# A change to a kernel

A Trainium2 kernel in raw Bass. Each change is traced through the code before it is run; then its result is given, and at the end why.

## The inputs

From the reference program:

~~~python
kernel_name = 'mk_adaln_ffn_d1_seqx_r4_c95fc1'
~~~

The reference program's inputs, by name, type and shape:

~~~text
x: float32 [32, 64, 1024]
itok_B_8_3872: int32 [32]
L0_cond_log_dt: float32 [64]
L0_cond_C: float32 [64, 64, 2]
L0_cond_log_A_real: float32 [64, 64]
L0_cond_A_imag: float32 [64, 64]
L0_cond_D: float32 [64]
L0_ffn_gate_qweight: int32 [128, 2752]
L0_ffn_gate_scales: float16 [8, 2752]
L0_ffn_gate_zeros: int32 [8, 344]
L0_ffn_up_qweight: int32 [128, 2752]
L0_ffn_up_scales: float16 [8, 2752]
L0_ffn_up_zeros: int32 [8, 344]
L0_ffn_down_qweight: int32 [344, 1024]
L0_ffn_down_scales: float16 [22, 1024]
L0_ffn_down_zeros: int32 [22, 128]
~~~

## The kernel

This version passes the check below. Parts that the changes do not touch are left out, as marked.

~~~python
from contextlib import ExitStack
import numpy as np
import concourse.bass as bass
from concourse import mybir
F32 = mybir.dt.float32
F32R = mybir.dt.float32r
F16 = mybir.dt.float16
BF16 = mybir.dt.bfloat16
I32 = mybir.dt.int32
U16 = mybir.dt.uint16
ALU = mybir.AluOpType
ACT = mybir.ActivationFunctionType
P = 128
B, H, L = 32, 64, 1024
NS = 64
HID, INTER, PACK, GROUP = 1024, 2752, 8, 128
# ... lines 17 to 23 stand in the diff
HALF = TOK // 2
HALF_G = NG // 2
KPAD = L + P
# ... lines 27 to 39 left out
MAGIC = float(1.5 * 2 ** 23)
TWO_PI = 2 * np.pi
PI1 = 6.28125
PI2 = float(np.float32(int((TWO_PI - PI1) * 2 ** 21) / 2 ** 21))
PI3 = float(np.float32(TWO_PI - PI1 - PI2))
# ... lines 45 to 47 left out
PI_BELOW = float(np.nextafter(np.float32(np.pi), np.float32(0)))
C_B, C_A, C_LCOL = 0, 32, 64
C_OFF, C_OFF_T, C_NHPI = 72, 73, 76
C_N = 80
def const_table():
    t = np.zeros((P, C_N), np.float32)
    t[:, C_B:C_B + 32] = np.arange(32)[::-1]
    t[:, C_A:C_A + 32] = 32 * np.arange(32)[::-1]
    t[:, C_LCOL:C_LCOL + KT] = P * np.arange(KT)[None, :] + np.arange(P)[::-1, None]
    real = np.arange(P) < NS
    t[:, C_OFF] = np.where(real, np.pi / 2, 0)
    t[:, C_OFF_T] = np.where(real, 0.25, 0)
    t[:, C_NHPI] = -np.pi / 2
    return t
# ... lines 62 to 67 stand in the diff
    def __init__(self, sem):
        self.sem, self.n = sem, 0
    def inc(self, ins):
        ins.then_inc(self.sem, 1)
        self.n += 1
    def value(self):
        return self.n
# ... lines 75 to 104 left out
def build_program(nc, x, itok, log_dt, C, log_A, A_imag, D, gq, gs, gz, uq, us, uz, dq, ds, dz,
# ... lines 106 to 110 left out
    with ExitStack() as ctx:
        def sb(name, shape, dt=F32):
            return ctx.enter_context(nc.sbuf_tensor(name, shape, dt))
        def sem(name):
            return ctx.enter_context(nc.semaphore(name))
        pair = [ctx.enter_context(nc.psum_tensor(f"pair{i}", [P, 2, 512], F32)) for i in range(4)]
        bank = [pair[i // 2][:, i % 2, :] for i in range(8)]
# ... lines 118 to 124 left out
        shifts = sb("shifts", [P, 2], I32)
        ident16 = sb("ident16", [P, P], F16)
        ident = sb("ident", [P, P])
        warm = sb("warm", [P, 1])
        with ExitStack() as over:
            def sbo(name, shape, dt=F32):
                return over.enter_context(nc.sbuf_tensor(name, shape, dt))
            u_all = sbo("u_all", [P, NG, KT, P])
            toep = sbo("toep", [P, TRING, L])
            size, theta, turns, arg = (sbo(n, [P, 16, 64]) for n in ("size", "theta", "turns", "arg"))
            right, left = theta[:, :, 0:32], theta[:, :, 32:64]
            cosine = turns[:, :, 0:32]
            k_sb = sbo("k_sb", [32, 16, 32])
            par = sbo("par", [P, 4, H])
            zero = sbo("zero", [H, P])
            with ExitStack() as early:
                def sbe(name, shape, dt=F32):
                    return early.enter_context(nc.sbuf_tensor(name, shape, dt))
                logs = sbe("logs", [H, 1 + NS])
                exps = sbe("exps", [H, 1 + NS])
                power = sbe("power", [H, 1 + NS])
                power_i = sbe("power_i", [H, 1 + NS], I32)
                rest = sbe("rest", [H, 1 + NS])
# ... lines 148 to 156 stand in the diff
            s_turn = sbo("s_turn", [P, 3, ROWS])
            s_rows = sbo("s_rows", [P, 3, 2, P], F16)
            s_full = sbo("s_full", [P, 3, 2, P])
# ... lines 160 to 163 left out
            tab = sbo("tab", [P, C_N])
# ... lines 165 to 184 left out
        ai_loaded, c_loaded, d_loaded = sem("ai_loaded"), sem("c_loaded"), sem("d_loaded")
        tab_in, ident_in_sb, lens_in = sem("tab_in"), sem("ident_in_sb"), sem("lens_in")
        x_loaded = [sem(f"x_loaded{i}") for i in range(NG)]
        logs_in, u_all_ready = sem("logs_in"), sem("u_all_ready")
# ... lines 189 to 195 stand in the diff
        u_turned, conv_mm, y_ready = sem("u_turned"), sem("conv_mm"), sem("y_ready")
        x1_cast, x1_split = sem("x1_cast"), sem("x1_split")
        rows_clear, rows_in, s_ready, s_turned = sem("rows_clear"), sem("rows_in"), sem("s_ready"), sem("s_turned")
# ... lines 199 to 205 stand in the diff
        q_loaded = [sem(f"q_loaded{i}") for i in range(QRING)]
        q_shifted, centered = sem("q_shifted"), sem("centered")
        gate_mm, gate_scaled, up_mm, up_scaled = sem("gate_mm"), sem("gate_scaled"), sem("up_mm"), sem("up_scaled")
        first_up_scaled = sem("first_up_scaled")
        narrow_first = sem("narrow_first")
        mid_done, midh_done, midl_done = sem("mid_done"), sem("midh_done"), sem("midl_done")
        down_mm, down_taken = sem("down_mm"), sem("down_taken")
        high_staged, high_stored, low_ready = sem("high_staged"), sem("high_stored"), sem("low_ready")
        high_in = [sem(f"high_in{i}") for i in range(KT)]
        o16_done = sem("o16_done")
        x_fin_in = [sem(f"x_fin_in{i}") for i in range(8)]
        last_mid, last_high, last_low = sem("last_mid"), sem("last_high"), sem("last_low")
        last_mm, last_taken = sem("last_mm"), sem("last_taken")
        last_scaled, last_summed = sem("last_scaled"), sem("last_summed")
        sum_mm, sum_copied = sem("sum_mm"), sem("sum_copied")
        last_turned, last_added = sem("last_turned"), sem("last_added")
        out_ready, out_stored = sem("out_ready"), [sem(f"out_stored{i}") for i in range(4)]
# ... lines 223 to 239 left out
        def x_rows(g):
            return bass.AP(x.tensor, g * (HG * L), [[H * L, B], [L, HG], [1, L]])
        def x_in(g):
            return u_all[:, g].rearrange("p c r -> p (c r)")
        def x_slot(hf, tt):
            if hf == 1 and tt >= 4:
                return q_in[tt - 4][:].rearrange("p g n -> p (g n)").bitcast(F32)
            return x_fin[:, tt % 4, :]
# ... lines 248 to 266 stand in the diff
                h0, n = CHUNKS[c]
                sp.wait_ge(k_sb_ready, c + 1)
                dst = bass.AP(kpad.tensor, h0 * KPAD, [[32, 32], [KPAD, n], [1, 32]])
                sp.dma_start(dst, k_sb[:, 0:n, :]).then_inc(k_stored, 16)
                sp.wait_ge(k_stored, 16 * (c + 1))
            def load_toeplitz(g):
                for hh in range(HG):
                    slot = HG * (g % 2) + hh
                    if g >= 2:
                        sp.wait_ge(conv_mm, (g - 2) * HG + hh + 1)
                    src = bass.AP(kpad.tensor, (g * HG + hh) * KPAD, [[1, P], [1, L]])
                    sp.dma_start(toep[:, slot, :], src).then_inc(t_loaded[slot], 16)
            def load_rows():
                sp.wait_ge(rows_clear, 2)
                for m, s in ((0, gs), (1, us)):
                    sp.dma_start(s_rows[:, m, 0, :],
                                 bass.AP(s.tensor, 0, [[P, 16], [INTER, G], [1, P]])).then_inc(rows_in, 16)
                    sp.dma_start(s_rows[0:5 * G, m, 1, :],
                                 bass.AP(s.tensor, 16 * P, [[P, 5], [INTER, G], [1, P]])).then_inc(rows_in, 16)
                    sp.dma_start(s_rows[5 * G:6 * G, 0, 1, M_TAIL * m:M_TAIL * m + M_TAIL],
                                 bass.AP(s.tensor, TAIL * P, [[INTER, G], [1, M_TAIL]])).then_inc(rows_in, 16)
                sp.dma_start(s_rows[:, 2, 0, :], bass.AP(ds.tensor, 0, [[P, P], [1, P]])).then_inc(rows_in, 16)
                sp.dma_start(s_rows[0:ROWS - P, 2, 1, :],
                             bass.AP(ds.tensor, P * P, [[P, ROWS - P], [1, P]])).then_inc(rows_in, 16)
                zw, row = P // PACK, INTER // PACK
                for m, z in ((0, gz), (1, uz)):
                    sp.dma_start(z_rows[:, m, 0, :],
                                 bass.AP(z.tensor, 0, [[zw, 16], [row, G], [1, zw]])).then_inc(rows_in, 16)
                    sp.dma_start(z_rows[0:5 * G, m, 1, :],
                                 bass.AP(z.tensor, 16 * zw, [[zw, 5], [row, G], [1, zw]])).then_inc(rows_in, 16)
                    sp.dma_start(z_rows[5 * G:6 * G, 0, 1, zw // 2 * m:zw // 2 * m + zw // 2],
                                 bass.AP(z.tensor, TAIL * zw, [[row, G], [1, zw // 2]])).then_inc(rows_in, 16)
# ... lines 299 to 310 stand in the diff
                    sp.dma_start(rows_back[e * TAIL:e * TAIL + TAIL, 15 - r],
                                 bass.AP(q.tensor, r * INTER, [[P, TAIL], [16 * INTER, G], [1, P]])
                                 ).then_inc(rows_back_in, 16)
                    sp.dma_start(rows_back[2 * TAIL, 15 - r, :, M_TAIL * e:M_TAIL * e + M_TAIL],
                                 bass.AP(q.tensor, r * INTER + P * TAIL, [[16 * INTER, G], [1, M_TAIL]])
                                 ).then_inc(rows_back_in, 16)
            def load_weights(m, tau):
# ... lines 318 to 333 left out
                else:
                    tile_at = 2 * TAIL if t == TAIL else "gu".index(m) * TAIL + t
                    sp.dma_start(q_in[slot][:].rearrange("p g n -> p (g n)"),
                                 bass.AP(rows_back.tensor, tile_at * 16 * G * P, [[G * P, 16], [0, PACK], [1, G * P]])
                                 ).then_inc(q_loaded[slot], 16)
                sp.dma_start(z_in[slot][:].rearrange("p g n -> p (g n)"),
                             bass.AP(zscr.tensor, ("gud".index(m) * ROWS + G * t) * P, [[0, P], [1, G * P]])
                             ).then_inc(q_loaded[slot], 16)
# ... lines 342 to 347 stand in the diff
                    sp.wait_ge(k_mm, NCH)
                    sp.wait_ge(x1_split, HALF_G)
# ... lines 350 to 362 left out
            def load_x(hf, tt):
                sp.dma_start(x_slot(hf, tt), x_rows(hf * HALF_G + tt)).then_inc(x_fin_in[tt if hf else tt % 4], 16)
# ... lines 365 to 415 left out
        def _(pool):
            pool.memset(d_row[:], 0.0).then_inc(d_clear, 1)
            pool.memset(zero[:], 0.0).then_inc(const_ready, 1)
            pool.memset(s_rows[:], 1.0).then_inc(rows_clear, 1)
# ... lines 420 to 425 stand in the diff
                pool.tensor_tensor(low_1[:, :, here], y_nat[:, g % 2], high[:, :, here].bitcast(F32), ALU.subtract
                                   ).then_inc(x1_split, 1)
            def split_mid(tau):
# ... lines 429 to 436 left out
                pool.tensor_tensor(low, whole, mid_h[0:n, tau % 2].bitcast(F32), ALU.subtract).then_inc(midl_done, 1)
                if is_tail(tau):
                    pool.wait_ge(midl_done, tau + 1)
            def split_second(kt):
                if kt:
                    pool.wait_ge(high_stored, 16 * kt)
                else:
                    pool.wait_ge(y_ready, 2 * NG)
# ... lines 445 to 463 left out
            for tb in range(2):
                here = slice(512 * tb, 512 * tb + 512)
                pool.wait_ge(last_high, tb + 1)
                pool.tensor_tensor(mid_h[M_TAIL:P, LAST % 2, here], sil[0:M_TAIL, tb],
                                   mid_h[0:M_TAIL, LAST % 2, here].bitcast(F32), ALU.subtract).then_inc(last_low, 1)
                pool.wait_ge(last_low, tb + 1)
            for e in BY_POOL:
                tb, hid = divmod(e, NH)
                here = slice(512 * tb, 512 * tb + 512)
                pool.wait_ge(last_scaled, pool_before(e) + 1)
                pool.wait_ge(down_taken, down_at(LAST - 1, hid) + 1)
# ... lines 475 to 534 stand in the diff
                for tb in range(2):
                    act.wait_ge(gate_mm, 2 * (G * tau + g) + tb + 1)
# ... lines 537 to 585 left out
        def _(dve):
            step = Count(dve_step)
            def do(*steps):
                for ins in steps:
                    step.inc(ins)
                dve.wait_ge(dve_step, step.value())
            def col(i):
                return tab[:, i:i + 1]
            dve.wait_ge(logs_in, 32)
            def times(out_, a_, b_):
                return dve.tensor_tensor(out_, a_, b_, ALU.mult)
            def fma(out_, a_, c, b_):
                return dve.scalar_tensor_tensor(out=out_, in0=a_, scalar=c, in1=b_, op0=ALU.mult, op1=ALU.add)
            def series(p, r):
                yield dve.tensor_scalar(p, r, 1 / 5040.0, None, ALU.mult)
                for c in (1 / 720.0, 1 / 120.0, 1 / 24.0, 1 / 6.0, 0.5, 1.0):
                    yield dve.scalar_tensor_tensor(out=p, in0=p, scalar=c, in1=r, op0=ALU.add, op1=ALU.mult)
            do(dve.tensor_scalar(logs[:], logs[:], -87.0, 88.0, ALU.max, ALU.min))
            do(dve.tensor_scalar(power[:], logs[:], 1 / LN2, None, ALU.mult))
            do(dve.tensor_scalar(power[:], power[:], MAGIC, MAGIC, ALU.add, ALU.subtract))
            do(fma(rest[:], power[:], -LN2_1, logs[:]), dve.tensor_scalar(power_i[:], power[:], 127.0, None, ALU.add))
            do(fma(rest[:], power[:], -LN2_2, rest[:]),
               dve.tensor_scalar(power_i[:], power_i[:], 23, None, ALU.logical_shift_left))
            for ins in series(exps[:], rest[:]):
                do(ins)
# ... lines 611 to 678 stand in the diff
                do(fma(a, tu, -PI2, a))
                do(fma(a, tu, -PI3, a))
# ... lines 681 to 697 stand in the diff
                if c > 0:
                    dve.wait_ge(k_stored, c * 16)
                do(dve.tensor_copy(k_sb[:, 0:n], k_ps[0:32, 0:32 * n].rearrange("p (h b) -> p h b", h=n)))
                d_piece = bass.AP(d_row[:].tensor, h0, [[H, 32], [1, n], [1, 1]])
                dve.tensor_tensor(k_sb[:, 0:n, 31:32], k_sb[:, 0:n, 31:32], d_piece, ALU.add).then_inc(k_sb_ready, 1)
            def take_conv(g):
                if 2 <= g < HALF_G:
                    dve.wait_ge(x1_split, g - 1)
                for k in range(2):
                    here = 0 if g < HALF_G else P * (g - HALF_G)
                    rows = y_nat[:, g % 2] if g < HALF_G else y2[:]
                    dve.wait_ge(conv_mm, g * HG + 2 * k + 2)
                    dve.tensor_tensor(
# ... lines 711 to 713 left out
                        ALU.mult).then_inc(y_ready, 1)
            def unpack_rows():
# ... lines 716 to 718 left out
                for a in range(4):
                    ins = dve.tensor_scalar(raw.rearrange("p (w a) -> p w a", a=4)[:, :, a], words, 4 * a, 15,
# ... lines 721 to 726 left out
                dve.tensor_tensor(s_full[:, 0:2], s_rows[:, 0:2], s_none[:], ALU.add).then_inc(s_ready, 1)
# ... lines 728 to 783 left out
            def take_down(tau, hid):
                hf, t = divmod(tau, NT)
                at = down_at(tau, hid)
# ... lines 787 to 793 left out
                else:
                    dve.wait_ge(down_taken, down_at(tau - 1, hid) + 1)
                    dve.scalar_tensor_tensor(out=acc[:, hid, :], in0=ps, scalar=scale, in1=acc[:, hid, :],
                                             op0=ALU.mult, op1=ALU.add).then_inc(down_taken, 1)
            def multiply_last(tb):
                n0, r0 = P - M_TAIL, G * TAIL + G - 1
                dve.wait_ge(gate_scaled, 2 * G * TILES - 1 + tb)
                dve.scalar_tensor_tensor(out=sil[0:M_TAIL, tb], in0=gate_ps[n0:P, tb], scalar=ratio[n0:P, 0, r0:r0 + 1],
                                         in1=sil[n0:P, tb], op0=ALU.mult, op1=ALU.mult).then_inc(last_mid, 1)
            def take_last(e):
                tb, hid = divmod(e, NH)
                here = slice(512 * tb, 512 * tb + 512)
                dve.wait_ge(last_mm, e + 1)
                dve.wait_ge(down_taken, down_at(LAST - 1, hid) + 1)
                dve.scalar_tensor_tensor(out=o16[:, hid, here], in0=last_ps(e),
                                         scalar=s_down[:, NH * TAIL + hid:NH * TAIL + hid + 1], in1=acc[:, hid, here],
                                         op0=ALU.mult, op1=ALU.add).then_inc(last_taken, 1)
            def finish_last(tt):
# ... lines 812 to 814 left out
                dve.tensor_tensor(to, last_turn_ps(tt), to, ALU.add).then_inc(last_added, 1)
            def finish(j):
                at = turn_at(j)
                dve.wait_ge(down_mm, at + 1)
                for i in range(2):
                    tt = 2 * j + i
                    dve.wait_ge(x_fin_in[tt % 4], 16 * (tt // 4 + 1))
                    to = x_slot(0, tt)
# ... lines 823 to 840 stand in the diff
                    take_kernel(chunk_begun_at(g - 2))
                take_conv(g)
# ... lines 843 to 849 stand in the diff
                    unpack_rows()
                if g == 7:
                    take_scales()
                if g == 13:
                    dve.wait_ge(shifts_in, 16)
# ... lines 855 to 857 left out
            for tau in range(TILES):
                for g in range(G):
# ... lines 860 to 875 left out
                    if tau == 0:
                        if g < G - 1:
                            scale_first_up(g)
                        if g < 6:
                            m, at = (("d", 0), ("g", 1), ("u", 1))[g // 2]
# ... lines 881 to 911 left out
                finish_last(tt)
        @block.tensor
# ... lines 914 to 957 stand in the diff
                    for d in range(KT):
                        mm = pe.matmul(
                            conv_ps[half_][k][:, base + B * d:base + 256],
                            toep[:, slot, P * (KT - 1 - d):P * (KT - d)],
                            u_all[:, g, 0:KT - d, B * hh:B * hh + B],
                            start=(d == 0), stop=(d == KT - 1))
                    mm.then_inc(conv_mm, 1)
            def turn_scales():
                pe.wait_ge(s_ready, 2)
                pe.wait_ge(u_all_ready, 2 * NG)
                for m in range(3):
                    to = s_ps[m // 2][:, 256 * (m % 2):256 * (m % 2) + ROWS]
                    pe.transpose(to[:, 0:P], s_full[:, m, 0, :], ident[:])
# ... lines 971 to 983 stand in the diff
                hf, t = divmod(tau, NT)
                if g == 0:
# ... lines 986 to 992 left out
                for tb in range(2):
# ... lines 994 to 997 left out
                    for part, rows in enumerate(parts_of(tau)):
                        mm = pe.matmul(gate_ps[:, tb, :], w["g"][tau % 2][:, g, :],
                                       rows[:, g, 512 * tb:512 * tb + 512],
                                       start=g == 0 and part == 0, stop=part == 1, skip_group_check=g > 0)
                    mm.then_inc(gate_mm, 1)
            def up(tau, g):
                if g == 0:
# ... lines 1005 to 1007 left out
                    if tau == 0:
                        pe.wait_ge(y_ready, 2 * NG - 2)
                for tb in range(2):
# ... lines 1011 to 1016 left out
                    for part, rows in enumerate(parts_of(tau)):
                        mm = pe.matmul(up_ps(tau)[:, tb, :], w["u"][full_before(tau) % 2][:, g, :],
# ... lines 1019 to 1021 left out
            def down(tau, hid):
                at = down_at(tau, hid)
# ... lines 1024 to 1033 left out
                for tb in range(2):
                    for part, mid in enumerate(parts):
                        mm = pe.matmul(unit_ps(tau, hid)[:, tb, :], w["d"][tau % 2][:, P * hid:P * hid + P],
# ... lines 1037 to 1065 left out
            def rows_second(tt):
                taken_before(NH)
                for hid in range(NH):
                    mm = pe.matmul(sum_ps(tt)[:, hid // 4, P * (hid % 4):P * (hid % 4) + P],
# ... lines 1070 to 1072 left out
            def turn_last(tt):
                taken_before(2 * NH)
                for hid in range(NH):
                    mm = pe.transpose(last_turn_ps(tt)[:, P * hid:P * hid + P], o16[:, hid, P * tt:P * tt + P], ident16[:])
                mm.then_inc(last_turned, 1)
            def turn_out(j):
                at = turn_at(j)
# ... lines 1080 to 1083 left out
                for i in range(2):
                    to = down_ps[at % 2][:, i, :].bitcast(F16)
                    for hid in range(NH):
                        mm = pe.transpose(to[:, P * hid:P * hid + P],
# ... lines 1088 to 1147 left out
~~~

## The check

Each version is built for the chip and then run in the instruction-level simulator with its race detector on. The run must end, and the outputs must be finite and agree with the reference within bounds. A version can fail by a data race, a semaphore race, a deadlock, NaN or inf, wrong values, a read of memory that it has not written, or a refusal by the build. The simulator fills memory that was never written with NaN and refuses most reads of bytes that still belong to an earlier tile.

## Change 1, to the kernel above

~~~diff
--- before.py
+++ after.py
@@ -17,7 +17,7 @@
 KT = L // P
 HG = 4
 NG = H // HG
-HC = 8
+HEAD_TURNS = 12
 CHUNKS = ((0, 4), (4, 4), (8, 8), (16, 8), (24, 8), (32, 8), (40, 8), (48, 8), (56, 8))
 NCH = len(CHUNKS)
 TOK = B * H
@@ -62,6 +62,8 @@
 def shift_table():
     p = np.arange(P)
     return (4 * np.stack([(P - 1 - p) % PACK, p % PACK], 1)).astype(np.int32)
+def place_of(c):
+    return (0, 4, 8)[c] if c < 3 else 8 * ((c + 1) % 2), CHUNKS[c][1]
 def chunk_begun_at(g):
     return next((c for c, (h0, n) in enumerate(CHUNKS) if c >= 3 and h0 // HG - 4 == g), None)
 class Count:
@@ -148,9 +150,12 @@
                 c_in = sbe("c_in", [H, NS, 2])
                 ai_in = sbe("ai_in", [H, NS])
                 dt, eA = exps[:, 0:1], exps[:, 1:1 + NS]
-                (are, are_arg, aim, exp_are, half_aim, arg_s, arg_c, sn, cs, em1, t1, t2, t3, zr, zi, inv) = (
-                    sbe(n, [H, NS]) for n in ("are", "are_arg", "aim", "exp_are", "half_aim", "arg_s", "arg_c", "sn",
-                                              "cs", "em1", "t1", "t2", "t3", "zr", "zi", "inv"))
+                (are, aim, exp_are, half_aim, arg_s, arg_c, sn, cs, t1, t2, t3, zr, p1, p2, p3, p4, inv) = (
+                    sbe(n, [H, NS]) for n in ("are", "aim", "exp_are", "half_aim", "arg_s", "arg_c", "sn", "cs", "t1",
+                                              "t2", "t3", "zr", "p1", "p2", "p3", "p4", "inv"))
+                norm, em1, near, near_0, w_re, w_im = (
+                    sbe(n, [H, NS]) for n in ("norm", "em1", "near", "near_0", "w_re", "w_im"))
+                far, v1, v2 = rest[:, 0:NS], power[:, 0:NS], logs[:, 0:NS]
             y_nat = sbo("y_nat", [P, 2, KT, P])
             with ExitStack() as once:
                 par_h = once.enter_context(nc.sbuf_tensor("par_h", [H, 4, 2, NS], F32))
@@ -189,7 +194,11 @@
         t_loaded = [sem(f"t_loaded{i}") for i in range(TRING)]
         k_stored, zero_stored, const_ready = sem("k_stored"), sem("zero_stored"), sem("const_ready")
         dve_step = sem("dve_step")
-        f_args, f_done = sem("f_args"), sem("f_done")
+        pool_step = sem("pool_step")
+        are_ready, aim_ready, first_args, first_done = sem("are_ready"), sem("aim_ready"), sem("first_args"), sem("first_done")
+        norm_ready, inv_ready, w_ready, em_ready = sem("norm_ready"), sem("inv_ready"), sem("w_ready"), sem("em_ready")
+        sizes_ready, sizes_done = sem("sizes_ready"), sem("sizes_done")
+        angles_ready, angles_done = sem("angles_ready"), sem("angles_done")
         par_ready, par_turned = sem("par_ready"), sem("par_turned")
         lr_ready, k_mm, k_sb_ready = sem("lr_ready"), sem("k_mm"), sem("k_sb_ready")
         d_clear, rows_back_in = sem("d_clear"), sem("rows_back_in")
@@ -199,7 +208,9 @@
         scales_ready = sem("scales_ready")
         z_ready, z_stored, shifts_in, ident16_ready = (
             sem("z_ready"), sem("z_stored"), sem("shifts_in"), sem("ident16_ready"))
-        turn_ps = bank[0:2]
+        turn_ps = bank[0:2] + bank[4:6]
+        def turned_in(g, k):
+            return turn_ps[(2 * g + k) % 4 if g < HEAD_TURNS else k]
         conv_ps = [bank[2:4], bank[4:6]]
         k_ps, par_ps = bank[6], bank[7]
         s_ps = bank[0:2]
@@ -248,19 +259,16 @@
         block = ctx.enter_context(nc.Block())
         @block.sync
         def _(sp):
-            sp.dma_start(logs[:, 0:1], log_dt.rearrange("(h o) -> h o", o=1)).then_inc(logs_in, 16)
             sp.dma_start(logs[:, 1:1 + NS], log_A).then_inc(logs_in, 16)
             sp.dma_start(ai_in[:], A_imag).then_inc(ai_loaded, 16)
+            sp.dma_start(c_in[:], C).then_inc(c_loaded, 16)
             sp.dma_start(tab[:], ctab).then_inc(tab_in, 16)
-            sp.dma_start(x_in(0), x_rows(0)).then_inc(x_loaded[0], 16)
-            sp.dma_start(ident[:], ident_in).then_inc(ident_in_sb, 16)
-            sp.dma_start(x_in(1), x_rows(1)).then_inc(x_loaded[1], 16)
-            sp.dma_start(c_in[:], C).then_inc(c_loaded, 16)
-            sp.dma_start(x_in(2), x_rows(2)).then_inc(x_loaded[2], 16)
+            for g in range(3, 6):
+                sp.dma_start(x_in(g), x_rows(g)).then_inc(x_loaded[g], 16)
             sp.wait_ge(d_clear, 1)
             sp.dma_start(d_row[31:32, :], D.rearrange("(o h) -> o h", o=1)).then_inc(d_loaded, 16)
             sp.dma_start(lens_i[:], bass.AP(itok.tensor, 0, [[0, P], [1, B]])).then_inc(lens_in, 16)
-            for g in range(3, NG):
+            for g in range(6, HEAD_TURNS):
                 sp.dma_start(x_in(g), x_rows(g)).then_inc(x_loaded[g], 16)
             sp.wait_ge(zero_stored, 16)
             def store_kernels(c):
@@ -299,12 +307,14 @@
                 sp.dma_start(z_rows[:, 2, 0, :], bass.AP(dz.tensor, 0, [[zw, P], [1, zw]])).then_inc(rows_in, 16)
                 sp.dma_start(z_rows[0:ROWS - P, 2, 1, :],
                              bass.AP(dz.tensor, P * zw, [[zw, ROWS - P], [1, zw]])).then_inc(rows_in, 16)
-            sp.dma_start(shifts[:], stab).then_inc(shifts_in, 16)
-            load_rows()
             store_kernels(0)
             load_toeplitz(0)
+            for g in range(HEAD_TURNS, HEAD_TURNS + 2):
+                sp.dma_start(x_in(g), x_rows(g)).then_inc(x_loaded[g], 16)
             store_kernels(1)
             load_toeplitz(1)
+            for g in range(HEAD_TURNS + 2, NG):
+                sp.dma_start(x_in(g), x_rows(g)).then_inc(x_loaded[g], 16)
             loads = 0
             def turn_rows(r):
                 for e, q in ((0, gq), (1, uq)):
@@ -342,6 +352,9 @@
             for g in range(NG - 2):
                 if g == 0:
                     store_kernels(2)
+                if g == 1:
+                    sp.dma_start(shifts[:], stab).then_inc(shifts_in, 16)
+                    load_rows()
                 if chunk_begun_at(g - 2) is not None:
                     store_kernels(chunk_begun_at(g - 2))
                 if g == NG - 4:
@@ -420,6 +433,44 @@
             pool.memset(z_rows[:], 0).then_inc(rows_clear, 1)
             pool.wait_ge(const_ready, 1)
             pool.dma_start(kpad[:, L:KPAD], zero[:]).then_inc(zero_stored, 16)
+            step = Count(pool_step)
+            def do(*steps):
+                for ins in steps:
+                    step.inc(ins)
+                pool.wait_ge(pool_step, step.value())
+            def both(out_, a_, b_, op):
+                return pool.tensor_tensor(out_, a_, b_, op)
+            pool.wait_ge(ai_loaded, 16)
+            pool.wait_ge(c_loaded, 16)
+            cr, ci = c_in[:, :, 0], c_in[:, :, 1]
+            do(both(norm[:], ai_in[:], ai_in[:], ALU.mult), both(w_re[:], ci, ai_in[:], ALU.mult),
+               both(w_im[:], cr, ai_in[:], ALU.mult))
+            pool.wait_ge(are_ready, 1)
+            do(pool.tensor_scalar(near_0[:], are[:], -0.25, 0.25, ALU.max, ALU.min),
+               both(v1, eA, eA, ALU.mult))
+            do(pool.tensor_scalar(near[:], near_0[:], 1 / 5040.0, 1 / 720.0, ALU.mult, ALU.add),
+               both(v2, cr, eA, ALU.mult))
+            both(norm[:], norm[:], v1, ALU.add).then_inc(norm_ready, 1)
+            for c in (1 / 120.0, 1 / 24.0, 1 / 6.0, 0.5, 1.0):
+                do(both(near[:], near[:], near_0[:], ALU.mult))
+                do(pool.tensor_scalar(near[:], near[:], c, None, ALU.add))
+            do(both(near[:], near[:], near_0[:], ALU.mult))
+            do(pool.tensor_scalar(near_0[:], are[:], -0.25, None, ALU.is_ge))
+            pool.wait_ge(first_done, 1)
+            do(both(near[:], near[:], near_0[:], ALU.mult),
+               pool.tensor_scalar(far, exp_are[:], 1.0, None, ALU.subtract),
+               pool.tensor_scalar(near_0[:], near_0[:], -1.0, 1.0, ALU.mult, ALU.add))
+            do(both(far, far, near_0[:], ALU.mult))
+            both(em1[:], near[:], far, ALU.add).then_inc(em_ready, 1)
+            do(both(v1, ci, eA, ALU.mult), both(w_re[:], w_re[:], v2, ALU.subtract))
+            do(both(w_im[:], w_im[:], v1, ALU.add))
+            pool.wait_ge(inv_ready, 1)
+            both(w_re[:], w_re[:], inv[:], ALU.mult).then_inc(w_ready, 1)
+            both(w_im[:], w_im[:], inv[:], ALU.mult).then_inc(w_ready, 1)
+            pool.wait_ge(aim_ready, 1)
+            for n in range(2):
+                pool.tensor_copy(par_h[:, 0, n, :], are[:]).then_inc(par_ready, 1)
+                pool.tensor_copy(par_h[:, 1, n, :], aim[:]).then_inc(par_ready, 1)
             for g in range(HALF_G):
                 pool.wait_ge(x1_cast, g + 1)
                 here = slice(P * g, P * g + P)
@@ -475,60 +526,57 @@
                 pool.tensor_tensor(o16[:, hid, here], scaled(e), acc[:, hid, here], ALU.add).then_inc(last_summed, 1)
         @block.scalar
         def _(act):
+            act.dma_start(logs[:, 0:1], log_dt.rearrange("(h o) -> h o", o=1)).then_inc(logs_in, 16)
+            act.dma_start(ident[:], ident_in).then_inc(ident_in_sb, 16)
+            for g in range(3):
+                act.dma_start(x_in(g), x_rows(g)).then_inc(x_loaded[g], 16)
+            def sizes(v, at, n):
+                act.wait_ge(sizes_ready, v)
+                act.activation(size[:, at:at + n], size[:, at:at + n], ACT.Exp).then_inc(sizes_done, 1)
+            def angles(c):
+                at, n = place_of(c)
+                act.wait_ge(angles_ready, c + 1)
+                act.activation(arg[:, at:at + n], arg[:, at:at + n], ACT.Sin).then_inc(angles_done, 1)
+                act.activation(cosine[:, at:at + n], cosine[:, at:at + n], ACT.Sin, bias=tab[:, C_NHPI:C_NHPI + 1]
+                               ).then_inc(angles_done, 1)
+            def take_turned(g, k):
+                act.wait_ge(u_turned, 2 * g + k + 1)
+                act.copy(u_all[:, g, 4 * k:4 * k + 4, :].rearrange("p c (h b) -> p c h b", h=HG),
+                         turned_in(g, k).rearrange("p (c b h) -> p c h b", c=4, h=HG)).then_inc(u_all_ready, 1)
+            def take_rows(g0, g1):
+                for g in range(g0, g1):
+                    for k in range(2):
+                        take_turned(g, k)
+            act.wait_ge(are_ready, 1)
+            act.activation(exp_are[:], are[:], ACT.Exp).then_inc(first_done, 1)
             act.wait_ge(ident_in_sb, 16)
-            act.copy(ident16[:], ident[:]).then_inc(ident16_ready, 1)
-            act.wait_ge(ident16_ready, 1)
-            def functions_first(i):
-                act.wait_ge(f_args, i + 1)
-                if i == 0:
-                    act.activation(exp_are[:], are_arg[:], ACT.Exp).then_inc(f_done, 1)
-                elif i == 1:
-                    act.activation(sn[:], arg_s[:], ACT.Sin).then_inc(f_done, 1)
-                else:
-                    act.activation(cs[:], arg_c[:], ACT.Sin).then_inc(f_done, 1)
-            def functions_exp(c):
-                n = CHUNKS[c][1]
-                act.wait_ge(f_args, c * 2 + 4)
-                act.activation(size[:, 0:n], size[:, 0:n], ACT.Exp).then_inc(f_done, 1)
-            def functions_sin(c):
-                n = CHUNKS[c][1]
-                act.wait_ge(f_args, c * 2 + 5)
-                act.activation(arg[:, 0:n], arg[:, 0:n], ACT.Sin).then_inc(f_done, 1)
-                act.activation(cosine[:, 0:n], cosine[:, 0:n], ACT.Sin, bias=tab[:, C_NHPI:C_NHPI + 1]).then_inc(f_done, 1)
-            def take_turned(g):
-                for k in range(2):
-                    act.wait_ge(u_turned, 2 * g + k + 1)
-                    act.copy(u_all[:, g, 4 * k:4 * k + 4, :].rearrange("p c (h b) -> p c h b", h=HG),
-                             turn_ps[k].rearrange("p (c b h) -> p c h b", c=4, h=HG)).then_inc(u_all_ready, 1)
-            take_turned(0)
-            functions_first(0)
-            act.activation(warm[:], ident16[:, 0:1], ACT.Sin)
-            take_turned(1)
-            functions_first(1)
-            functions_first(2)
-            for g in range(2, 7):
-                take_turned(g)
-            functions_exp(0)
-            take_turned(7)
-            functions_sin(0)
-            take_turned(8)
-            take_turned(9)
-            functions_exp(1)
-            take_turned(10)
-            take_turned(11)
-            functions_sin(1)
-            take_turned(12)
-            functions_exp(2)
-            functions_sin(2)
+            act.activation(warm[:], ident[:, 0:1], ACT.Sin)
+            act.wait_ge(first_args, 1)
+            act.activation(sn[:], arg_s[:], ACT.Sin).then_inc(first_done, 1)
+            act.wait_ge(first_args, 2)
+            act.activation(cs[:], arg_c[:], ACT.Sin).then_inc(first_done, 1)
+            take_rows(0, 4)
+            sizes(1, 0, 8)
+            act.activation(warm[:], ident[:, 0:1], ACT.Sin)
+            take_turned(4, 0)
+            angles(0)
+            take_turned(4, 1)
+            take_rows(5, 10)
+            angles(1)
+            take_rows(10, HEAD_TURNS)
+            sizes(2, *place_of(2))
+            angles(2)
             for g in range(NG):
-                if g < 3:
-                    take_turned(13 + g)
+                if HEAD_TURNS + g < NG:
+                    take_rows(HEAD_TURNS + g, HEAD_TURNS + g + 1)
                 if g < HALF_G:
                     act.wait_ge(y_ready, 2 * g + 2)
                     act.copy(high[:, :, P * g:P * g + P], y_nat[:, g % 2]).then_inc(x1_cast, 1)
                 if chunk_begun_at(g) is not None:
-                    functions_exp(chunk_begun_at(g))
-                    functions_sin(chunk_begun_at(g))
+                    sizes(chunk_begun_at(g), *place_of(chunk_begun_at(g)))
+                    angles(chunk_begun_at(g))
+                if g == 4:
+                    act.copy(ident16[:], ident[:]).then_inc(ident16_ready, 1)
             act.activation(warm[:], tab[:, 0:1], ACT.Silu)
             def scale_gate(tau, g):
                 hf, t = divmod(tau, NT)
@@ -611,68 +659,57 @@
             do(dve.scalar_tensor_tensor(out=exps[:], in0=exps[:], scalar=1.0, in1=power_i[:].bitcast(F32),
                                         op0=ALU.add, op1=ALU.mult))
             dve.wait_ge(ai_loaded, 16)
-            do(dve.tensor_scalar(are[:], eA, dt, -1.0, ALU.mult, ALU.mult),
-               dve.tensor_scalar(aim[:], ai_in[:], dt, None, ALU.mult),
-               times(inv[:], eA, eA), times(t3[:], ai_in[:], ai_in[:]))
-            dve.tensor_copy(are_arg[:], are[:]).then_inc(f_args, 1)
-            do(dve.tensor_scalar(half_aim[:], aim[:], 0.5, None, ALU.mult),
-               dve.tensor_scalar(t2[:], are[:], -0.25, 0.25, ALU.max, ALU.min),
-               dve.tensor_tensor(inv[:], inv[:], t3[:], ALU.add))
-            poly = series(em1[:], t2[:])
+            dve.tensor_scalar(are[:], eA, dt, -1.0, ALU.mult, ALU.mult).then_inc(are_ready, 1)
+            dve.tensor_scalar(aim[:], ai_in[:], dt, None, ALU.mult).then_inc(aim_ready, 1)
+            dve.wait_ge(aim_ready, 1)
+            do(dve.tensor_scalar(half_aim[:], aim[:], 0.5, None, ALU.mult))
             do(dve.tensor_scalar(t1[:], half_aim[:], 1 / TWO_PI, None, ALU.mult),
-               dve.tensor_scalar(zr[:], half_aim[:], 1 / TWO_PI, 0.25, ALU.mult, ALU.add),
-               dve.reciprocal(inv[:], inv[:]), next(poly))
+               dve.tensor_scalar(zr[:], half_aim[:], 1 / TWO_PI, 0.25, ALU.mult, ALU.add))
             do(dve.tensor_scalar(t1[:], t1[:], MAGIC, MAGIC, ALU.add, ALU.subtract),
-               dve.tensor_scalar(zr[:], zr[:], MAGIC, MAGIC, ALU.add, ALU.subtract), next(poly))
-            do(fma(arg_s[:], t1[:], -PI1, half_aim[:]), fma(arg_c[:], zr[:], -PI1, half_aim[:]), next(poly))
-            do(fma(arg_s[:], t1[:], -PI2, arg_s[:]), fma(arg_c[:], zr[:], -PI2, arg_c[:]), next(poly))
-            do(fma(arg_s[:], t1[:], -PI3, arg_s[:]), fma(arg_c[:], zr[:], -PI3, arg_c[:]), next(poly))
-            do(dve.tensor_scalar(arg_c[:], arg_c[:], 0.25 * TWO_PI, PI_BELOW, ALU.add, ALU.min), next(poly))
-            dve.tensor_scalar(arg_s[:], arg_s[:], -PI_BELOW, PI_BELOW, ALU.max, ALU.min).then_inc(f_args, 1)
-            dve.tensor_scalar(arg_c[:], arg_c[:], -PI_BELOW, None, ALU.max).then_inc(f_args, 1)
-            do(next(poly))
-            dve.wait_ge(f_done, 1)
-            do(dve.tensor_scalar(t1[:], exp_are[:], 1.0, None, ALU.subtract),
-               dve.tensor_tensor(half_aim[:], t2[:], are[:], ALU.is_equal))
-            do(times(em1[:], em1[:], half_aim[:]), dve.tensor_scalar(zi[:], half_aim[:], -1.0, 1.0, ALU.mult, ALU.add))
-            do(times(t1[:], t1[:], zi[:]))
-            dve.wait_ge(f_done, 3)
-            do(dve.tensor_tensor(em1[:], em1[:], t1[:], ALU.add),
-               dve.scalar_tensor_tensor(out=t3[:], in0=sn[:], scalar=-2.0, in1=sn[:], op0=ALU.mult, op1=ALU.mult),
+               dve.tensor_scalar(zr[:], zr[:], MAGIC, MAGIC, ALU.add, ALU.subtract))
+            do(fma(arg_s[:], t1[:], -PI1, half_aim[:]), fma(arg_c[:], zr[:], -PI1, half_aim[:]))
+            do(fma(arg_s[:], t1[:], -PI2, arg_s[:]), fma(arg_c[:], zr[:], -PI2, arg_c[:]))
+            do(fma(arg_s[:], t1[:], -PI3, arg_s[:]), fma(arg_c[:], zr[:], -PI3, arg_c[:]))
+            dve.tensor_scalar(arg_s[:], arg_s[:], -PI_BELOW, PI_BELOW, ALU.max, ALU.min).then_inc(first_args, 1)
+            do(dve.tensor_scalar(arg_c[:], arg_c[:], 0.25 * TWO_PI, PI_BELOW, ALU.add, ALU.min))
+            dve.tensor_scalar(arg_c[:], arg_c[:], -PI_BELOW, None, ALU.max).then_inc(first_args, 1)
+            dve.wait_ge(norm_ready, 1)
+            dve.reciprocal(inv[:], norm[:]).then_inc(inv_ready, 1)
+            dve.wait_ge(first_done, 3)
+            do(dve.scalar_tensor_tensor(out=t3[:], in0=sn[:], scalar=-2.0, in1=sn[:], op0=ALU.mult, op1=ALU.mult),
                dve.scalar_tensor_tensor(out=zr[:], in0=sn[:], scalar=2.0, in1=cs[:], op0=ALU.mult, op1=ALU.mult))
+            dve.wait_ge(em_ready, 1)
             do(dve.scalar_tensor_tensor(out=t2[:], in0=t3[:], scalar=1.0, in1=em1[:], op0=ALU.add, op1=ALU.mult),
                times(zr[:], zr[:], exp_are[:]))
             do(dve.tensor_tensor(t1[:], t3[:], t2[:], ALU.add))
-            do(times(arg_s[:], zr[:], ai_in[:]), times(t3[:], t1[:], eA),
-               times(arg_c[:], zr[:], eA), times(t2[:], t1[:], ai_in[:]))
-            do(dve.tensor_tensor(zr[:], arg_s[:], t3[:], ALU.subtract),
-               dve.scalar_tensor_tensor(out=zi[:], in0=arg_c[:], scalar=-1.0, in1=t2[:], op0=ALU.mult,
-                                        op1=ALU.subtract))
-            do(times(zr[:], zr[:], inv[:]), times(zi[:], zi[:], inv[:]))
-            dve.wait_ge(c_loaded, 16)
-            cr, ci = c_in[:, :, 0], c_in[:, :, 1]
-            do(times(t1[:], cr, zr[:]), times(t2[:], ci, zi[:]), times(t3[:], cr, zi[:]), times(em1[:], ci, zr[:]))
-            do(dve.tensor_tensor(t1[:], t1[:], t2[:], ALU.subtract), dve.tensor_tensor(t3[:], t3[:], em1[:], ALU.add))
-            for n in range(2):
-                dve.tensor_copy(par_h[:, 0, n, :], are[:]).then_inc(par_ready, 1)
-                dve.tensor_copy(par_h[:, 1, n, :], aim[:]).then_inc(par_ready, 1)
-                dve.tensor_scalar(par_h[:, 2, n, :], t1[:], 2.0 - 4.0 * n, None, ALU.mult).then_inc(par_ready, 1)
-                dve.tensor_scalar(par_h[:, 3, n, :], t3[:], 2.0 - 4.0 * n, None, ALU.mult).then_inc(par_ready, 1)
+            dve.wait_ge(w_ready, 2)
+            def twice(out_, a_, b_):
+                return dve.scalar_tensor_tensor(out=out_, in0=a_, scalar=2.0, in1=b_, op0=ALU.mult, op1=ALU.mult)
+            do(twice(p1[:], t1[:], w_re[:]), twice(p2[:], zr[:], w_im[:]),
+               twice(p3[:], t1[:], w_im[:]), twice(p4[:], zr[:], w_re[:]))
+            dve.tensor_tensor(par_h[:, 2, 0, :], p1[:], p2[:], ALU.add).then_inc(par_ready, 1)
+            dve.scalar_tensor_tensor(out=par_h[:, 2, 1, :], in0=p1[:], scalar=-1.0, in1=p2[:], op0=ALU.mult,
+                                     op1=ALU.subtract).then_inc(par_ready, 1)
+            dve.tensor_tensor(par_h[:, 3, 0, :], p4[:], p3[:], ALU.subtract).then_inc(par_ready, 1)
+            dve.tensor_tensor(par_h[:, 3, 1, :], p3[:], p4[:], ALU.subtract).then_inc(par_ready, 1)
             dve.wait_ge(par_turned, 1)
             do(dve.tensor_copy(par[:], par_ps[:, 0:4 * H].rearrange("p (v h) -> p v h", v=4)))
-            def wide(v, c, n):
-                h0, channels = CHUNKS[c]
+            def wide(v, h0, channels, n):
                 return bass.AP(par[:].tensor, h0 + v * H, [[4 * H, P], [1, channels], [0, n]])
-            def exponents(c):
-                return bass.AP(tab[:].tensor, C_B, [[C_N, P], [0, CHUNKS[c][1]], [1, 64]])
-            def arguments(c):
-                n = CHUNKS[c][1]
-                if c:
-                    dve.wait_ge(lr_ready, c)
-                    dve.wait_ge(k_mm, c)
-                dve.tensor_tensor(size[:, 0:n], wide(0, c, 64), exponents(c), ALU.mult).then_inc(f_args, 1)
-                do(dve.tensor_tensor(theta[:, 0:n], wide(1, c, 64), exponents(c), ALU.mult))
-                a, th, tu = arg[:, 0:n], theta[:, 0:n], turns[:, 0:n]
+            def exponents(channels):
+                return bass.AP(tab[:].tensor, C_B, [[C_N, P], [0, channels], [1, 64]])
+            def exp_sizes(h0, at, n):
+                dve.tensor_tensor(size[:, at:at + n], wide(0, h0, n, 64), exponents(n), ALU.mult
+                                  ).then_inc(sizes_ready, 1)
+            def turn_angles(c):
+                h0, (at, n) = CHUNKS[c][0], place_of(c)
+                if c >= 3:
+                    dve.wait_ge(k_mm, c - 1)
+                    exp_sizes(h0, at, n)
+                do(dve.tensor_tensor(theta[:, at:at + n], wide(1, h0, n, 64), exponents(n), ALU.mult))
+            def reduce_angles(c):
+                at, n = place_of(c)
+                a, th, tu = arg[:, at:at + n], theta[:, at:at + n], turns[:, at:at + n]
                 do(dve.tensor_scalar(tu, th, 1 / TWO_PI, col(C_OFF_T), ALU.mult, ALU.add))
                 do(dve.tensor_scalar(tu, tu, MAGIC, MAGIC, ALU.add, ALU.subtract))
                 do(fma(a, tu, -PI1, th))
@@ -681,17 +718,19 @@
                 do(dve.tensor_scalar(a, a, col(C_OFF), PI_BELOW, ALU.add, ALU.min))
                 do(dve.tensor_scalar(a, a, -PI_BELOW, None, ALU.max))
                 b = a[:, :, 32:64]
-                dve.scalar_tensor_tensor(out=cosine[:, 0:n], in0=b, scalar=-1.0, in1=b, op0=ALU.mult, op1=ALU.max
-                                         ).then_inc(f_args, 1)
+                dve.scalar_tensor_tensor(out=cosine[:, at:at + n], in0=b, scalar=-1.0, in1=b, op0=ALU.mult, op1=ALU.max
+                                         ).then_inc(angles_ready, 1)
             def combine(c):
-                n = CHUNKS[c][1]
-                a, b = arg[:, 0:n, 32:64], cosine[:, 0:n]
-                dve.wait_ge(f_done, c * 3 + 6)
-                dve.tensor_tensor(right[:, 0:n], size[:, 0:n, 0:32], arg[:, 0:n, 0:32], ALU.mult)
-                do(dve.tensor_tensor(a, a, wide(2, c, 32), ALU.mult))
-                do(dve.tensor_tensor(b, b, wide(3, c, 32), ALU.mult))
+                h0, (at, n) = CHUNKS[c][0], place_of(c)
+                here = slice(at, at + n)
+                a, b = arg[:, here, 32:64], cosine[:, here]
+                dve.wait_ge(sizes_done, max(c, 1))
+                dve.wait_ge(angles_done, 2 * c + 2)
+                dve.tensor_tensor(right[:, here], size[:, here, 0:32], arg[:, here, 0:32], ALU.mult)
+                do(dve.tensor_tensor(a, a, wide(2, h0, n, 32), ALU.mult))
+                do(dve.tensor_tensor(b, b, wide(3, h0, n, 32), ALU.mult))
                 do(dve.tensor_tensor(a, a, b, ALU.subtract))
-                dve.tensor_tensor(left[:, 0:n], a, size[:, 0:n, 32:64], ALU.mult).then_inc(lr_ready, 1)
+                dve.tensor_tensor(left[:, here], a, size[:, here, 32:64], ALU.mult).then_inc(lr_ready, 1)
             def take_kernel(c):
                 h0, n = CHUNKS[c]
                 dve.wait_ge(k_mm, c + 1)
@@ -823,18 +862,23 @@
                     dve.tensor_tensor(to, down_ps[at % 2][:, i, :].bitcast(F16), to, ALU.add
                                       ).then_inc(out_ready if i == 0 else down_taken, 1)
             dve.wait_ge(tab_in, 16)
-            arguments(0)
-            combine(0)
+            exp_sizes(0, 0, 8)
+            turn_angles(0)
+            reduce_angles(0)
             dve.wait_ge(lens_in, 16)
             do(dve.tensor_copy(lens[:], lens_i[:]))
+            combine(0)
+            turn_angles(1)
+            dve.wait_ge(d_loaded, 16)
+            take_kernel(0)
+            reduce_angles(1)
             for c in range(KT):
                 dve.tensor_scalar(mask_t[:, c, :], lens[:], col(C_LCOL + c), None, ALU.is_gt)
-            dve.wait_ge(d_loaded, 16)
-            take_kernel(0)
-            arguments(1)
             combine(1)
+            exp_sizes(8, 8, 8)
+            turn_angles(2)
             take_kernel(1)
-            arguments(2)
+            reduce_angles(2)
             combine(2)
             for g in range(NG):
                 if chunk_begun_at(g - 2) is not None:
@@ -843,7 +887,8 @@
                 if g == 0:
                     take_kernel(2)
                 if chunk_begun_at(g) is not None:
-                    arguments(chunk_begun_at(g))
+                    turn_angles(chunk_begun_at(g))
+                    reduce_angles(chunk_begun_at(g))
                 if chunk_begun_at(g - 1) is not None:
                     combine(chunk_begun_at(g - 1))
                 if g == 3:
@@ -914,44 +959,45 @@
         def _(pe):
             pe.wait_ge(ident_in_sb, 16)
             def turn(g):
+                pe.wait_ge(x_loaded[g], 16)
                 for k in range(2):
-                    if k == 0:
-                        pe.wait_ge(x_loaded[g], 16)
-                    if g:
-                        pe.wait_ge(u_all_ready, 2 * g + k - 1)
+                    n = 2 * g + k
+                    if n >= 4:
+                        pe.wait_ge(u_all_ready, n - 3 if g < HEAD_TURNS else n - 1)
                     for c in range(4 * k, 4 * k + 4):
-                        mm = pe.transpose(turn_ps[k][:, P * (c % 4):P * (c % 4) + P], x_in(g)[:, P * c:P * c + P],
+                        mm = pe.transpose(turned_in(g, k)[:, P * (c % 4):P * (c % 4) + P], x_in(g)[:, P * c:P * c + P],
                                           ident[:])
                     mm.then_inc(u_turned, 1)
-            for g in range(6):
+            for g in range(3):
                 turn(g)
             pe.wait_ge(par_ready, 8)
             for v in range(4):
                 mm = pe.transpose(par_ps[:, v * H:(v + 1) * H], par_h[:, v, :, :].rearrange("p n s -> p (n s)"),
                                   ident[0:H, 0:H])
             mm.then_inc(par_turned, 1)
-            for g in range(6, 10):
+            for g in range(3, 7):
                 turn(g)
             def multiply_kernel(c):
                 pe.wait_ge(lr_ready, c + 1)
                 if c:
                     pe.wait_ge(k_sb_ready, c)
-                for h in range(CHUNKS[c][1]):
-                    mm = pe.matmul(k_ps[0:32, 32 * h:32 * h + 32], left[:, h, :], right[:, h, :],
+                at, n = place_of(c)
+                for h in range(n):
+                    mm = pe.matmul(k_ps[0:32, 32 * h:32 * h + 32], left[:, at + h, :], right[:, at + h, :],
                                    start=True, stop=True)
                 mm.then_inc(k_mm, 1)
             def convolve(hc, q):
                 g, half_ = hc * 4 + q, q % 2
                 for hh in range(HG):
-                    if g < 2 and hh == 1:
-                        multiply_kernel(1 + g)
+                    if g == 1 and hh == 1:
+                        multiply_kernel(2)
                     if hh == 3 and chunk_begun_at(g - 2) is not None:
                         multiply_kernel(chunk_begun_at(g - 2))
                     n = HG * g + hh
                     slot, k = n % TRING, hh // 2
                     pe.wait_ge(t_loaded[slot], 16 * (n // TRING + 1))
                     if hh == 0:
-                        pe.wait_ge(u_all_ready, 2 * g + 2)
+                        pe.wait_ge(u_all_ready, 2 * HEAD_TURNS if g == 1 else 2 * g + 2)
                     if hh % 2 == 0 and g >= 2:
                         pe.wait_ge(y_ready, g * 2 + k - 3)
                     base = 256 * (hh % 2)
@@ -971,13 +1017,14 @@
                     mm = pe.transpose(to[:, P:ROWS], s_full[0:ROWS - P, m, 1, :], ident[0:ROWS - P, 0:ROWS - P])
                 mm.then_inc(s_turned, 1)
             multiply_kernel(0)
-            for g in range(10, 13):
+            for g in range(7, HEAD_TURNS):
                 turn(g)
+            multiply_kernel(1)
             for hc in range(NG // 4):
                 for q in range(4):
                     convolve(hc, q)
-                    if 4 * hc + q < 3:
-                        turn(13 + q)
+                    if HEAD_TURNS + 4 * hc + q < NG:
+                        turn(HEAD_TURNS + 4 * hc + q)
                     if 4 * hc + q == 5:
                         turn_scales()
             def gate(tau, g):
~~~

### Trace

1. Hunks in order.
- Constants: `HC` goes, `HEAD_TURNS = 12` comes.
- `place_of(c)`: slots in `size/theta/turns/arg`.
- Early tiles: 23 of [64,64] instead of 16; `far, v1, v2` are slices of `rest, power, logs`.
- Semaphores: `f_args/f_done` become `are_ready`, `aim_ready`, `first_*`, `sizes_*`, `angles_*`, `norm_ready`, `inv_ready`, `w_ready`, `em_ready`, `pool_step`.
- `turn_ps`: banks 0,1,4,5, indexed by `turned_in`.
- SP: load order, with `load_rows` and `shifts` moved to g == 1.
- Pool: new parameter chain.
- ACT: new DMAs, new order, `ident16` at g == 4.
- DVE: parameter chain, split `turn_angles/reduce_angles`, new start order.
- PE: `turn`, `multiply_kernel`, `convolve` waits and order.

2. Early tiles against later ones. `y_nat` is allocated after `early` closes, so it covers the same bytes: 2*8*128*4 = 8192 B. Early now holds 5*260 = 1300, `c_in` 512, `ai_in` 256, 23*256 = 5888, total 7956 B. With 260 rounded to 288 it is 8096 B. That stays under 8192, so `par_h`, allocated after `y_nat`, does not meet live early tiles at that padding. The first `y_nat` write is in `take_conv(0)`, behind `dve.wait_ge(par_turned, 1)`, itself behind `par_ready` 8, whose last Pool part follows every Pool read of early tiles. ACT's reads are covered by `first_done` 3.

3. Pool reuse of `power`, `logs`, `rest`. Does DVE still read them? `are_ready` is raised by an instruction issued after the `do` that finishes `exps`; all reads of those three precede it under `do` waits. Pool writes `v1`, `v2` after `are_ready` 1 and `far` after `first_done` 1. Ordered.

4. Pool chain, read-after-write. `norm, w_re, w_im` share one `do`; `near_0, v1` one `do`; `near, v2` one `do`; `norm + v1` follows both. Horner: x/5040 + 1/720, then *x + c for 1/120 to 1, then *x: the same expm1 polynomial. `near*mask`, `far`, and `near_0 = 1 - near_0` share one `do`: the third overwrites what the first reads. The Trainium skill, on the GPSIMD engine, says a core starts instruction N+1 once it has finished its share of N; the operands lie on the same partitions, so each core reads before it overwrites. The later `v1` write after `norm + v1` is closed by the `do` waits between them. `em1` uses `near` and `far`, both waited for.

5. Is Pool allowed these operands? All are SBUF fp32 tiles on 64 partitions, no PSUM; the operations are mult, add, subtract, max, min, is_ge with immediates. Nothing in the printed rules forbids them.

6. Algebra. A = -eA + i*ai, conj(A)*C = (ci*ai - cr*eA) - i(cr*ai + ci*eA). Code: `w_re` = ci*ai - cr*eA; `w_im` = cr*ai + ci*eA, the negated imaginary part. With E-1 = t1 + i*zr: real = t1*w_re + zr*w_im, imaginary = zr*w_re - t1*w_im. `p1 + p2` and `p4 - p3`, each with factor 2, match; n = 1 gives -p1-p2 and p3-p4, the old factor -2. The mask `are >= -0.25` equals the old clamp test, since are is never positive.

7. Parameter handshakes. `first_done` is raised by ACT alone, exp, sn, cs in order; Pool waits for 1, DVE for 3. `norm_ready` -> reciprocal -> `inv_ready` -> `w_ready` 2 -> DVE `twice`. `par_ready`: Pool 4 + DVE 4 = 8. `logs_in` takes 16 from ACT and 16 from SP, and DVE waits for the full 32, so no partial count is relied on.

8. Turn banks. n = 2g+k. n = 0..3 use banks 0,1,4,5 with no wait. n = 4 waits `u_all_ready` 1, so unit 0 is copied; n = 23 waits 20, covering unit 19 in the same bank. g = 12: n = 24 waits 23, covering unit 20 in bank 0; n = 25 waits 24; n = 26 waits 25, covering unit 24. Banks 4,5 are also `conv_ps[1]`: could convolve(1) overwrite units 22, 23 before ACT reads them? `2 * HEAD_TURNS if g == 1` waits 24. convolve(0) uses banks 2,3, which turns never touch. ACT copies go back into the same `c` columns that PE has finished reading, by `u_turned`.

9. Slots. Chunks 0,1,2 take 0-3, 4-7, 8-15; c = 3 takes 0-7, c = 4 8-15, c = 8 8-15. Was the removed `lr_ready` wait needed? For c = 3, `k_mm` 2 means both matmul groups of slots 0-7 ended, and PE had waited `lr_ready` 2; c = 4 waits `k_mm` 3, covering chunk 2; c = 8 waits 7, covering chunk 6. `theta`, which holds left and right, is therefore free. `exp_sizes(0, 0, 8)` serves chunks 0 and 1, matched by `max(c, 1)`; chunk 2 waits `sizes_done` 2, chunk 3 waits 3 against ACT's `sizes(3, ...)`. `angles_done` 2c+2 fits two increments per chunk.

10. Progress at the start. ACT: exp, sn, cs need only DVE. PE: turn 0-2 needs `u_all_ready` 2, from `take_rows(0, 4)`. Row 3 needs turn(3), behind `par_ready` 8, which needs only earlier ACT work. `sizes(1)` follows DVE's `par_turned`. turn(6), k = 1 waits 10, met by row 4 after `angles(0)`. `multiply_kernel(0)` needs `lr_ready` 1 from `combine(0)`. DVE `take_kernel(0)` then `reduce_angles(1)`; ACT `take_rows(5, 10)` gives 20, enough for turn(11). `multiply_kernel(1)` needs `combine(1)`, which needs `angles(1)`, placed after row 9. `take_kernel(1)` needs `k_mm` 2 and `k_stored` 16. No cycle.

11. Progress in the loop. convolve(0), turn(12) (x 12 is issued after `load_toeplitz(0)`), convolve(1) waits 24: rows 10,11 follow `angles(1)`. `multiply_kernel(2)` needs `combine(2)`, after `sizes(2)`, `angles(2)`. DVE `take_kernel(2)` at g = 0 waits `k_mm` 3, free by then. turn(13) waits 26, from row 12 at ACT g = 0. turn(14) waits 28 at most, from row 13 at ACT g = 1, after `angles(3)`, which DVE feeds at g = 0. multiply 3 in convolve(2) needs the combine at DVE g = 1, after conv(1). turn_scales' 32 arrives from ACT g = 3.

12. Moved reads. `load_rows` is issued at SP g = 1, `unpack_rows` stands at DVE g = 3; its wait is in omitted lines. `shifts_in` is waited for at g = 13. `ident16` is written at ACT g = 4; its PE waits are omitted, the printed uses are late. `warm` reads `ident` after `ident_in_sb`. `s_turn` (over `par_h`) is printed without its writer, but belongs to the scale work of g >= 5. `mask_t` reads `lens` after its `do`. `d_loaded` precedes `take_kernel(0)`.

13. Nothing printed yields a failure. The riskiest new access is convolve(1) writing banks 4,5 where turns landed; the wait for `2 * HEAD_TURNS` closes it. Next is the early-tile total against 8192 B. Remaining doubt: omitted waits and Pool write-after-read treatment. The version is expected to pass.

Verdict before the run: it passes the check (chance of passing: 80 in 100).

### Result

The version passed the check. It also gave the right result on a Trainium2 chip.

## Why change 1 passed

A near version read memory that it had not written, or went out of bounds:

~~~text
RuntimeError: Attempt to read data for sbuf tensor w_re (id: 56) accessed memory that's potentially conflicting with
  - par_h (line 161, 
~~~

From that version to this one (the hunks that bear on the fault; 3 others are left out):

~~~diff
--- before.py
+++ after.py
@@ -459,13 +459,13 @@
             pool.wait_ge(first_done, 1)
             do(both(near[:], near[:], near_0[:], ALU.mult),
-               pool.tensor_scalar(far[:], exp_are[:], 1.0, None, ALU.subtract),
+               pool.tensor_scalar(far, exp_are[:], 1.0, None, ALU.subtract),
                pool.tensor_scalar(near_0[:], near_0[:], -1.0, 1.0, ALU.mult, ALU.add))
-            do(both(far[:], far[:], near_0[:], ALU.mult))
-            both(em1[:], near[:], far[:], ALU.add).then_inc(em_ready, 1)
-            do(both(v1[:], ci, eA, ALU.mult), both(c_re[:], c_re[:], v2[:], ALU.subtract))
-            do(both(c_im[:], c_im[:], v1[:], ALU.add))
+            do(both(far, far, near_0[:], ALU.mult))
+            both(em1[:], near[:], far, ALU.add).then_inc(em_ready, 1)
+            do(both(v1, ci, eA, ALU.mult), both(w_re[:], w_re[:], v2, ALU.subtract))
+            do(both(w_im[:], w_im[:], v1, ALU.add))
             pool.wait_ge(inv_ready, 1)
-            both(w_re[:], c_re[:], inv[:], ALU.mult).then_inc(w_ready, 1)
-            both(w_im[:], c_im[:], inv[:], ALU.mult).then_inc(w_ready, 1)
+            both(w_re[:], w_re[:], inv[:], ALU.mult).then_inc(w_ready, 1)
+            both(w_im[:], w_im[:], inv[:], ALU.mult).then_inc(w_ready, 1)
             pool.wait_ge(aim_ready, 1)
             for n in range(2):
~~~

The easiest place to break is the layout of the short-lived tiles. `early` closes before `y_nat` and `par_h` are allocated, so `y_nat` reuses its bytes, and `par_h` does too if `early` is larger than `y_nat`. `y_nat` takes 2·8·128·4 = 8192 B per partition and acts as a buffer: `par_h` starts just past it, likely at offset 8192 from the start of `early`.

In this version `early` holds 5·260 + 512 + 256 + 23·256 = 7956 B, or 8096 B if each 260 is padded to 288. Nothing reaches `par_h`. The line that keeps this is `far, v1, v2 = rest[:, 0:NS], power[:, 0:NS], logs[:, 0:NS]`, together with building `w_re` and `w_im` in place.

The near version used `far`, `v1`, `v2`, `c_re` and `c_im` as tiles of their own. With the rest unchanged that makes 28 such tiles, 9236 B unpadded, which is past 8192. Its declarations are not printed, so the exact offset of `w_re` is not shown; the message puts it on bytes of `par_h`. Pool writes `par_h` with `pool.tensor_copy(par_h[:, 0, n, :], are[:])` after computing `w_re`, while DVE's `twice` still has to read it. The message names exactly `w_re` and `par_h`; that the read is the one in `twice` is likely. The refusal of bytes that belong to another tile is the check's stated rule; the sizes come from the code.

The reused scratch is free because `are_ready` follows the last `do` on `exps`. `y_nat` is first written after `par_turned`.

The trace in hindsight. The forecast was right. Step 2 decided it: its sums, 7956 and 8096 against 8192, recount, and they are the margin the near version broke. Step 3 closes the scratch reuse that buys this margin.

One false phrase, step 10: "exp, sn, cs need only DVE". `sn` and `cs` also stand behind `act.wait_ge(ident_in_sb, 16)`, a DMA that ACT itself starts; no cycle follows.

Step 13 ranked the turn banks riskier than the tile total, while the near run failed on the total. The `ident16` and `unpack_rows` checks in step 12 rested on left-out waits. The pass settles those, and the Pool ordering doubt, for the simulator; the chip run gave the right result too.

To carry over. When a change adds tiles to a scope whose bytes are reused after it closes, add up the scope in bytes and compare it with the offset of the first later tile that is written while the old ones are still read.
